# A change to a kernel

A Trainium2 kernel in raw Bass. Each change is traced through the code before it is run; then its result is given, and at the end why.

## The inputs

The reference program's inputs, by name, type and shape:

~~~text
L0_attn_x: float32 [8, 512, 128]
L0_attn_qkv_w: float32 [384, 128]
L0_attn_qkv_b: float32 [384]
L0_attn_proj_w: float32 [128, 128]
L0_attn_proj_b: float32 [128]
L0_ffn_Wqkv: float32 [6, 128, 3072]
L0_ffn_q_scale: float32 [6, 64]
L0_ffn_k_scale: float32 [6, 64]
L0_ffn_Wo: float32 [6, 1024, 128]
L0_ffn_ln_g: float32 [6, 128]
L0_ffn_ln_b: float32 [6, 128]
L0_ffn_W1: float32 [6, 128, 682]
L0_ffn_b1: float32 [6, 682]
L0_ffn_W2: float32 [6, 341, 128]
L0_ffn_b2: float32 [6, 128]
~~~

## The kernel

This version passes the check below. Parts that the changes do not touch are left out, as marked.

~~~python
import numpy as np
import concourse.bass as bass
from concourse import mybir
from contextlib import ExitStack
F32 = mybir.dt.float32
BF16 = mybir.dt.bfloat16
ALU = mybir.AluOpType
ACT = mybir.ActivationFunctionType
AX = mybir.AxisListType
D = 128
B = 8
S = 512
T = S // 128
HEADS = 16
LAYERS = 6
HD = D // HEADS
A_SCALE = 1.0 / float(np.sqrt(HD))
ROWS = 64
WD = 64
INNER = HEADS * WD
WIN = 32
# ... lines 22 to 25 left out
FF = 341
FC = [128, 128, FF - 256]
EPS = 1e-5
NVEC = 9
def flat(ap):
    return ap.rearrange("p a b -> p (a b)")
def program(nc, xT, a_wT, a_b, a_pT, a_pb, a_rope, win_rope, masks, ident_in,
            wqkv, wo, w1, w2, vecs, qk_scale, outT):
    ctx = ExitStack()
    with ctx:
        def sem(name):
            return ctx.enter_context(nc.semaphore(name))
# ... lines 38 to 41 left out
        x1 = sb(ctx, "x1", [128, B, S])
        xres = sb(ctx, "xres", [128, B + 1, S])
        xn = sb(ctx, "xn", [128, B, S])
        ident = sb(ctx, "ident", [128, 128])
# ... lines 46 to 68 left out
        def alone(engine):
            engine.sem_inc(waited, 1)
        def ln_copy(act, src, b0, shift):
            for k in range(2):
                if shift:
                    act.activation(ln_x[0:64, k, :], src[0:64, b0 + k, :], ACT.Copy)
                    act.activation(ln_x[64:128, k, 1:S], src[64:128, b0 + k, 0:S - 1], ACT.Copy).then_inc(ln_x_ready, 1)
                else:
                    act.activation(ln_x[:, k, :], src[:, b0 + k, :], ACT.Copy).then_inc(ln_x_ready, 1)
# ... lines 78 to 100 left out
        def ln_finish(dve, dst, b0, v, gain=None, bias=None):
# ... lines 102 to 107 left out
            if gain is not None:
                for k in range(2):
                    dve.wait_ge(ln_n_ready, v + k + 1 - 2 * B)
                    dve.tensor_scalar(dst[:, b0 + k, :], ln_n[:, k, :], gain, bias, ALU.mult, ALU.add).then_inc(ln_done, 1)
            dve.wait_ge(ln_done, v + 2)
            alone(dve)
# ... lines 114 to 125 left out
        part = ExitStack()
# ... lines 127 to 129 left out
        w_proj_a = sb(part, "w_proj_a", [128, D])
        bias_proj = sb(part, "bias_proj", [128, 1])
# ... lines 132 to 134 left out
        rot_a = sb(part, "rot_a", [128, T, 2 * D])
        rot_b = sb(part, "rot_b", [128, T, 2 * D])
        rest = sb(part, "rest", [128, T, 2 * D])
        qk_st = sb(part, "qk_st", [128, 2, T * HEADS, ROWS], BF16)
        qkT = sb(part, "qkT", [128, 2, 2, HEADS // 2, S], BF16)
        v_a = sb(part, "v_a", [128, 2, T, HEADS, 32])
# ... lines 141 to 143 left out
        mx_T = sb(part, "mx_T", [24, S], BF16)
        pT_a = [sb(part, f"pT_a{k}", [128, 4, S - 128 * k]) for k in range(T)]
        o_a = sb(part, "o_a", [128, 2, S])
        rs_a = sb(part, "rs_a", [128, T, 4])
        ao_t = sb(part, "ao_t", [128, T, D])
        ao_a = sb(part, "ao_a", [128, S])
        s1_psum = ps(part, "s1_psum", [128, 2, S])
        s2_psum = ps(part, "s2_psum", [128, 2, S])
        o_psum = ps(part, "o_psum", [128, 2, S])
        tr_psum = ps(part, "tr_psum", [128, 2, S], BF16)
        m_psum = ps(part, "m_psum", [128, S])
# ... lines 155 to 158 left out
        a_v = sem("a_v")
        a_rota = sem("a_rota")
        a_rotb = sem("a_rotb")
        a_rope_done = sem("a_rope_done")
# ... lines 163 to 168 stand in the diff
        s1_done = sem("s1_done")
        max_done = sem("max_done")
        mx_step = sem("mx_step")
        mt_in = sem("mt_in")
        s2_done = sem("s2_done")
        p_ready = sem("p_ready")
        pv_a = sem("pv_a")
        o_read = sem("o_read")
        ot_a = sem("ot_a")
        rs_ready = sem("rs_ready")
        ao_ready = sem("ao_ready")
        aot_done = sem("aot_done")
        aot_read = sem("aot_read")
        a_out = sem("a_out")
        a_done = sem("a_done")
        UNITS1 = [(0, [0, 1, 2, 3])] + [(1, [0, 1]), (1, [2, 3])] + [(j, [e]) for j in (2, 3) for e in range(4)]
        UNITS2 = [(k, [e]) for k in (0, 1) for e in range(4)] + [(2, [0, 1]), (2, [2, 3])] + [(3, [0, 1, 2, 3])]
        NQ = len(UNITS1)
        NU = 4 * NQ
        LAST = {3: 0, 7: 1, 9: 2, 10: 3}
        def unit(units, p):
            quad = p // NQ
            return (quad // 2, (quad + (units is UNITS2)) % 2) + units[p % NQ]
        Q_PARTS = (slice(0, 3), slice(4, 6), slice(3, 4))
        K_PARTS = (slice(2, 5), slice(1, 6, 4), slice(0, 1))
        MROW = 6 * HD
        def st_part(i, n):
            return qk_st[:, i, :, 0:MROW].rearrange("p t (r d) -> p t r d", d=HD)[:, :, (Q_PARTS, K_PARTS)[i][n], :]
        def by_head(tile, i):
            return tile[:, :, :].rearrange("p j (h d) -> p j h d", d=HD)[:, :, HEADS * i:HEADS * i + HEADS, :]
        def spread(ap, reps):
            return ap.unsqueeze(3).broadcast_to([128, T, HEADS, reps, HD])
        def places(ap):
            return ap.rearrange("p (j h) r d -> p j h r d", h=HEADS)
        def since(engine, semaphore, value):
# ... lines 204 to 222 stand in the diff
                sp.dma_start(x1[:, :, :], xT).then_inc(x_in, 16)
                sp.dma_start(ident[:, :], ident_in).then_inc(const_in, 16)
                sp.dma_start(mask_f[:, :], masks).then_inc(const_in, 16)
                sp.dma_start(w_qkv_a[:, :], a_wT).then_inc(const_in, 16)
                sp.dma_start(bias_a[:, :], a_b.partition_broadcast(128)).then_inc(const_in, 16)
# ... lines 228 to 241 stand in the diff
                pool.memset(mean_w[:, :], 1.0 / D).then_inc(const_ready, 1)
                pool.memset(eps_col[:, :], EPS).then_inc(const_ready, 1)
                pool.memset(v_a[:, :, :, :, :], 1.0).then_inc(const_ready, 1)
                pool.memset(qk_st[:, 0, :, :], 0.0).then_inc(const_ready, 1)
                pool.memset(qk_st[:, 1, :, :], -1.0).then_inc(const_ready, 1)
                pool.wait_ge(const_in, 7 * 16)
# ... lines 248 to 254 stand in the diff
                        pool.tensor_copy(v_a[:, 1 - parity, :, :, 0:HD],
                                         qkv_a[:, :, 2 * D:3 * D].rearrange("p j (h d) -> p j h d", d=HD)).then_inc(a_v, 1)
                    if prep:
                        s = t + 2
                        half = HD // 2
                        qk = qkv_a[:, :, 0:2 * D].rearrange("p j (h d) -> p j h d", d=HD)
                        ra = rot_a[:, :, :].rearrange("p j (h d) -> p j h d", d=HD)
                        rb = rot_b[:, :, :].rearrange("p j (h d) -> p j h d", d=HD)
                        def table(i, lo, hi):
                            return rope_a[:, :, i, lo:hi].unsqueeze(2).broadcast_to([128, T, 2 * HEADS, hi - lo])
                        pool.wait_ge(a_qkv, 4 * s + 4)
                        since(pool, parts_ready, 2 * s)
                        alone(pool)
                        pool.tensor_tensor(ra, qk, table(0, 0, HD), ALU.mult).then_inc(a_rota, 1)
                        pool.tensor_tensor(rb[:, :, :, 0:half], qk[:, :, :, half:HD], table(1, half, HD), ALU.mult).then_inc(a_rotb, 1)
                        pool.tensor_tensor(rb[:, :, :, half:HD], qk[:, :, :, 0:half], table(1, 0, half), ALU.mult).then_inc(a_rotb, 1)
                        pool.wait_ge(a_rota, s + 1)
# ... lines 272 to 278 stand in the diff
                            pool.tensor_tensor(by_head(rest, i), by_head(rot_a, i),
                                               places(st_part(i, 0))[:, :, :, 0, :], ALU.subtract).then_inc(rest_ready, 1)
                        pool.wait_ge(rest_ready, 2 * s + 2)
# ... lines 282 to 289 stand in the diff
                                               places(st_part(i, 1))[:, :, :, 0, :], ALU.subtract).then_inc(parts_ready, 1)
                slots(pool, slot)
            @block.scalar
            def _(act):
                act.wait_ge(x_in, 16)
                act.wait_ge(const_ready, 7)
                with act.Fori(0, B // 2) as pair:
# ... lines 297 to 357 stand in the diff
                    b0 = pair * 2
                    ln_scalar(act, x1, b0, b0 + B, ln_bank)
            @block.tensor
            def _(pe):
                pe.wait_ge(const_in, 7 * 16)
                pe.wait_ge(const_ready, 7)
                with pe.Fori(0, B // 2) as pair:
# ... lines 365 to 395 stand in the diff
                        if one:
                            for i, e in enumerate(es1):
                                ins = nc.tensor.matmul(s1_psum[:, p % 2, w1 * i + w1 - 128:w1 * i + w1], ident_bf[:, :],
                                                       mask_bf[:, 0:128], start=False, stop=e == es1[-1])
                            ins.then_inc(s1_done, 1)
                        if two:
                            for i, e in enumerate(es2):
# ... lines 403 to 420 stand in the diff
                        pe.wait_ge(o_read, 4 * t + quad + 3)
                        if quad == 0 and prep:
                            pe.wait_ge(a_qkv, 4 * (t + 3))
                        elif quad == 0:
                            pe.wait_ge(a_done, t + 1)
                        else:
                            pe.wait_ge(ao_ready, 4 * t + quad + 4)
                        alone(pe)
                        for j in range(T):
                            ins = nc.tensor.transpose(m_psum[:, 128 * j:128 * j + 128], o_a[:, quad % 2, 128 * j:128 * j + 128],
                                                      ident[:, :])
                        ins.then_inc(ot_a, 1)
                    def fill(at, n, g):
                        since(pe, tr_read, fills + at)
                        alone(pe)
                        pr = 4 * g + 2 * (n % 2)
                        for c in range(2):
                            for j in range(T):
                                r = HEADS * j + 2 * (pr + c)
                                ins = nc.tensor.transpose(tr_psum[:, c, 128 * j:128 * j + 128],
# ... lines 441 to 448 stand in the diff
                        ins.then_inc(tr_done, 1)
                    def project(j):
                        if j == 0:
                            pe.wait_ge(a_x, t + 3)
                            since(pe, a_done, t + 1)
                        else:
                            pe.wait_ge(a_qkv, 4 * (t + 2) + j)
# ... lines 456 to 500 stand in the diff
                    b0 = pair * 2
                    ln_tensor(pe, b0 + B, ln_bank)
            @block.vector
            def _(dve):
# ... lines 505 to 507 left out
                with dve.Fori(0, B // 2) as pair:
                    b0 = pair * 2
                    ln_vector(dve, xn, b0, b0, ln_bank)
                dve.sem_inc(a_done, 1)
                dve.sem_inc(ao_ready, 4)
                dve.sem_inc(o_read, 2)
# ... lines 514 to 536 stand in the diff
                        if step % 2 == 0:
                            src = m if step == 0 else rest4
                            ins = dve.tensor_copy(parts[:, :, :, step // 2, :], src)
                        else:
                            src = m if step == 1 else rest4
                            ins = dve.tensor_tensor(rest4, src, parts[:, :, :, step // 2, :], ALU.subtract)
                        ins.then_inc(mx_step, 1)
                    def normalise(quad):
                        g, par = quad // 2, (quad + 1) % 2
                        dve.wait_ge(ot_a, 4 * t + quad + 3)
                        dve.wait_ge(ao_ready, 4 * t + quad + 4)
                        alone(dve)
                        o = m_psum[:, :].rearrange("p (j e d) -> p j e d", j=T, e=4)
                        dve.reciprocal(rs_a[:, :, :], o[:, :, :, HD]).then_inc(rs_ready, 1)
                        dve.wait_ge(rs_ready, 4 * t + quad + 1)
                        alone(dve)
# ... lines 553 to 582 stand in the diff
                    ln_vector(dve, xres, b0, b0 + B, ln_bank)
        part.close()
        part = ExitStack()
# ... lines 586 to 662 left out
        HW = HALF * WD
# ... lines 664 to 673 left out
        def stream(engine, l, step):
            for st in range(STEPS):
                step(HEAD, 0, l * B, st)
            with engine.Fori(1, B) as b:
                for st in range(STEPS):
                    step(BODY, b, l * B + b, st)
            for st in range(LAG):
                step(TAIL, B, l * B + B, st)
        with nc.Block() as block:
            @block.sync
            def _(sp):
                sp.dma_start(rope_base[:, :, :], win_rope).then_inc(base_in, 16)
                with sp.Fori(0, LAYERS) as l:
                    sp.wait_ge(attn_done, l * (B * T) + 1)
                    sp.dma_start(w_qkv[:, :], wqkv[l, :, :]).then_inc(attn_w_in, 16)
                    sp.dma_start(w_o[:, :, :], wo[l, :, :, :]).then_inc(attn_w_in, 16)
                    sp.dma_start(scale_bc[:, :], qk_scale[l, :].partition_broadcast(128)).then_inc(attn_w_in, 16)
                    sp.wait_ge(ffn_done, l * B + B)
                    sp.dma_start(vec[:, :], vecs[l, :, :]).then_inc(ffn_w_in, 16)
                    sp.dma_start(w_1[:, :], w1[l, :, :]).then_inc(ffn_w_in, 16)
                    sp.dma_start(w_2[:, :, :], w2[l, :, :, :]).then_inc(ffn_w_in, 16)
                with sp.Fori(0, B) as b:
                    sp.wait_ge(fin, b + 1)
                    sp.dma_start(outT[:, b, :], x1[:, b, :]).then_inc(out_done, 16)
                sp.wait_ge(out_done, 16 * B)
            @block.gpsimd
            def _(pool):
# ... lines 701 to 707 left out
                with pool.Fori(0, LAYERS) as l:
# ... lines 709 to 711 left out
                    with pool.Fori(0, B) as b:
                        base = (l * B + b) * STEPS
                        for i in range(STEPS):
# ... lines 715 to 717 left out
                            pool.tensor_tensor(flat(rots[:, k, :, :]), flat(rota[:, k, :, :]), flat(rotb[:, k, :, :]),
                                               ALU.add).then_inc(rots_ready, 1)
                            pool.wait_ge(ss_ready, n + 1)
                            alone(pool)
# ... lines 722 to 725 left out
            def _(act):
# ... lines 727 to 729 left out
                def copy_proj(base, i, q):
                    act.wait_ge(proj_done, 4 * (base + i) + q + 1)
                    dst = raw[:, i % 2, q, :] if q < 2 else flat(v_t[:, i % 4, 2 * q - 4:2 * q - 2, :])
                    act.activation(dst, pj_psum[:, q % 2, :], ACT.Copy).then_inc(proj_read, 1)
                def squares(base, i):
                    n = base + i
                    act.wait_ge(proj_read, 4 * n + 4)
                    act.activation(flat(sq[:, i % 2, :, :]), flat(raw[:, i % 2, :, :]), ACT.Square).then_inc(sq_ready, 1)
                def copy_t(base, i, q):
# ... lines 739 to 741 left out
                    act.activation(dst, t_psum[:, :].rearrange("p (c t) -> p c t", c=4), ACT.Copy).then_inc(t_read, 1)
                def exponentials(base, i):
                    act.wait_ge(sub_ready, base + i + 1)
                    act.activation(flat(pe_[:, i % 2, :, :]), flat(pr[:, i % 2, :, :]), ACT.Exp).then_inc(exp_ready, 1)
                def copy_pt(base, i):
                    act.wait_ge(pt_done, base + i + 1)
                    act.activation(pT[:, i % 2, :], t_psum[:, :], ACT.Copy).then_inc(pt_read, 1)
                def copy_ot(base, i):
                    act.wait_ge(ot_done, base + i + 1)
                    act.activation(flat(oT[:, i % 2, :, :]), ow_psum[:, :], ACT.Copy).then_inc(ot_read, 1)
                def copy_xs(b, j):
                    to = WIN + 128 * j
                    lo = 0 if j else 1
                    act.activation(xs[0:64, to:to + 128], xres[0:64, b, 128 * j:128 * j + 128], ACT.Copy)
                    act.activation(xs[64:128, to + lo:to + 128], xres[64:128, b, 128 * j + lo - 1:128 * j + 127],
                                   ACT.Copy).then_inc(xs_ready, 1)
                def step(mode, b, u, st):
                    def run(stage, lag, *more):
                        if runs(mode, st, lag):
                            _, v, i = place(b, u, st, lag)
# ... lines 762 to 803 left out
            def _(pe):
                pe.wait_ge(pad_zero, 5)
                pe.wait_ge(ln_done, 2 * B)
                def proj(base, i, q):
# ... lines 808 to 810 left out
                    if q < 2:
                        at = WIN + 128 * j
                        ins = nc.tensor.matmul(pj_psum[:, q, :], xs[:, at:at + 128], w_qkv[:, col:col + HW],
                                               start=True, stop=True)
                    else:
                        for w in (2 * q - 4, 2 * q - 3):
                            at = 128 * j + WIN * w
                            for par in range(2):
                                cols = w_qkv[:, col:col + HW].rearrange("p (c r d) -> p r c d", r=2, d=WD)[:, par, :, :]
                                to = 256 * (w % 2)
                                ins = nc.tensor.matmul(pj_psum[64 * par:64 * par + 64, q % 2, to:to + 256],
                                                       xs[:, at:at + 64], cols, start=True, stop=True)
                    ins.then_inc(proj_done, 1)
                def t_qk(base, i, q):
# ... lines 825 to 829 left out
                    for c in range(4):
                        ins = nc.tensor.transpose(t_psum[:, 128 * c:128 * c + 128],
                                                  qkn[:, i % 2, q, 128 * c:128 * c + 128], ident[:, :])
                    ins.then_inc(t_done, 1)
                def scores(base, i):
                    j, g = i // 2, i % 2
                    pe.wait_ge(t_read, 2 * (base + i) + 2)
                    first = 128 + (0 if j == 0 else 256)
                    for par in range(2):
                        nc.tensor.matmul(s_psum[:, par, 0:256], ident_bf[:, :], mask_bf[:, first:first + 256],
                                         start=True, stop=False)
                    for par in range(2):
                        r = slice(64 * par, 64 * par + 64)
                        for c in range(4):
                            for w in range(4):
                                ins = nc.tensor.matmul(s_psum[32 * w:32 * w + 32, par, 64 * c:64 * c + 64],
                                                       qT[r, i % 2, c, 32 * w:32 * w + 32],
                                                       kT[r, 4 * g + c, 128 * j + 32 * w:128 * j + 32 * w + 64],
                                                       start=False, stop=c == 3)
                    ins.then_inc(s_done, 1)
                def t_p(base, i):
                    pe.wait_ge(exp_ready, base + i + 1)
                    for c in range(4):
                        ins = nc.tensor.transpose(t_psum[:, 128 * c:128 * c + 128],
                                                  flat(pe_[:, i % 2, 2 * c:2 * c + 2, :]), ident[:, :])
                    ins.then_inc(pt_done, 1)
                def values(base, i, par):
                    n = base + i
                    pe.wait_ge(pt_read, n + 1)
                    pe.wait_ge(proj_read, 4 * n + 6)
                    alone(pe)
                    r = slice(64 * par, 64 * par + 64)
                    for c in range(4):
                        for w in range(4):
                            ins = nc.tensor.matmul(ov_psum[32 * w:32 * w + 32, par, 64 * c:64 * c + 64],
                                                   pT[r, i % 2, 128 * c + 32 * w:128 * c + 32 * w + 32],
                                                   v_t[r, i % 4, w, 64 * c:64 * c + 64], start=True, stop=True)
                    if par:
                        ins.then_inc(pv_done, 1)
# ... lines 869 to 1066 left out
    scale = base[None, :] ** ((t - f(S // 2)) / f(WIN // 2))[:, None]
    c, s = np.cos(ang), np.sin(ang)
    rows = []
# ... lines 1070 to 1112 left out
~~~

## The check

Each version is built for the chip and then run in the instruction-level simulator with its race detector on. The run must end, and the outputs must be finite and agree with the reference within bounds. A version can fail by a data race, a semaphore race, a deadlock, NaN or inf, wrong values, a read of memory that it has not written, or a refusal by the build. The simulator fills memory that was never written with NaN and refuses most reads of bytes that still belong to an earlier tile.

## Change 1, to the kernel above

~~~diff
--- before.py
+++ after.py
@@ -163,6 +163,7 @@
         part1_ready = sem("part1_ready")
         rest_ready = sem("rest_ready")
         part2_ready = sem("part2_ready")
+        part2_again = sem("part2_again")
         parts_ready = sem("parts_ready")
         tr_done = sem("tr_done")
         tr_read = sem("tr_read")
@@ -204,19 +205,29 @@
             if not (isinstance(value, int) and value < 1):
                 engine.wait_ge(semaphore, value)
         def fills_before(t):
-            return 0 if isinstance(t, int) and t < -1 else 10 * t + 14
+            if isinstance(t, int) and t < 0:
+                return (0, 4)[t + 2]
+            if isinstance(t, int) and t == B - 1:
+                return 10 * t + 9
+            return 10 * t + 13
         def slots(engine, slot):
-            slot(-2, 0, True, False, False)
-            slot(-1, 1, True, True, False)
+            slot(-2, 0, (True, False, False), (True, False))
+            slot(-1, 1, (True, True, False), (True, True))
             with engine.Fori(0, B // 2 - 1) as pair:
-                slot(pair * 2, 0, True, True, True)
-                slot(pair * 2 + 1, 1, True, True, True)
-            slot(B - 2, 0, False, True, True)
-            slot(B - 1, 1, False, False, True)
-        FILL_AT = (1, 3, 5, 7)
-        PROJ_AT = (2, 4, 6, 8)
+                slot(pair * 2, 0, (True, True, True), (True, True))
+                slot(pair * 2 + 1, 1, (True, True, True), (True, True))
+            slot(B - 2, 0, (False, True, True), (False, True))
+            slot(B - 1, 1, (False, False, True), (False, False))
+        HEAD_UNITS = 13
+        PROJ_AT = (13, 14, 16, 17)
+        LAST_MAXIMA_AT = 13
+        FILL_AT = (14, 16, 18, 20)
         MAXIMA_AT = NU // 2 + 7
-        PART1_AT = 20
+        PART1_AT = 26
+        PART2_AT = 33
+        LAST_FILL_AT = (37, 39, 41, 43)
+        OUT_AT = 7
+        OUT_T_AT, PROJ_OUT_AT = NU + 9, NU + 11
         with nc.Block() as block:
             @block.sync
             def _(sp):
@@ -228,14 +239,18 @@
                 sp.dma_start(w_proj_a[:, :], a_pT).then_inc(const_in, 16)
                 sp.dma_start(bias_proj[:, :], a_pb).then_inc(const_in, 16)
                 sp.dma_start(rope_a[:, :, :, :], a_rope).then_inc(const_in, 16)
-                def slot(t, parity, prep, one, two):
+                def slot(t, parity, now, after):
+                    _, one, two = now
+                    def place_maxima(at, buf, g):
+                        sp.wait_ge(tr_read, fills_before(t) + at + 1)
+                        for par in range(2):
+                            r = ROWS * par + MROW
+                            sp.dma_start(qkT[r:r + 3, buf, 0, 4 * g:4 * g + 4, :],
+                                         mx_T[12 * par:12 * par + 12, :]).then_inc(mt_in, 16)
+                    if two:
+                        place_maxima(0, parity, 1)
                     if one:
-                        for g in range(2):
-                            sp.wait_ge(tr_read, fills_before(t) + (5, 9 if prep else 6)[g])
-                            for par in range(2):
-                                r = 64 * par + MROW
-                                sp.dma_start(qkT[r:r + 3, 1 - parity, 0, 4 * g:4 * g + 4, :],
-                                             mx_T[12 * par:12 * par + 12, :]).then_inc(mt_in, 16)
+                        place_maxima(two + 4, 1 - parity, 0)
                 slots(sp, slot)
             @block.gpsimd
             def _(pool):
@@ -248,7 +263,8 @@
                 pool.tensor_copy(ident_bf[:, :], ident[:, :]).then_inc(const_ready, 1)
                 pool.tensor_copy(mask_bf[:, :], mask_f[:, :]).then_inc(const_ready, 1)
                 pool.wait_ge(const_ready, 7)
-                def slot(t, parity, prep, one, two):
+                def slot(t, parity, now, after):
+                    prep, one, two = now
                     if one:
                         pool.wait_ge(ao_ready, 4 * t + 4)
                         alone(pool)
@@ -272,7 +288,7 @@
                         pool.wait_ge(a_rotb, 2 * s + 2)
                         alone(pool)
                         pool.tensor_tensor(rot_a[:, :, :], rot_a[:, :, :], rot_b[:, :, :], ALU.add).then_inc(a_rope_done, 1)
-                        pool.wait_ge(part1_ready, 2 * s + 2)
+                        pool.wait_ge(part1_ready, 6 * s + 2)
                         pool.wait_ge(a_rope_done, s + 1)
                         alone(pool)
                         for i in range(2):
@@ -282,8 +298,7 @@
                         alone(pool)
                         for i in range(2):
                             pool.tensor_copy(places(st_part(i, 1))[:, :, :, 0, :], by_head(rest, i)).then_inc(part2_ready, 1)
-                            pool.tensor_copy(places(st_part(i, 1))[:, :, :, 1, :], by_head(rest, i)).then_inc(part2_ready, 1)
-                        pool.wait_ge(part2_ready, 4 * s + 4)
+                        pool.wait_ge(part2_ready, 2 * s + 2)
                         alone(pool)
                         for i in range(2):
                             pool.tensor_tensor(places(st_part(i, 2))[:, :, :, 0, :], by_head(rest, i),
@@ -297,61 +312,69 @@
                     b0 = pair * 2
                     ln_scalar(act, x1, b0, b0, ln_bank)
                 act.wait_ge(ln_done, B)
-                def slot(t, parity, prep, one, two):
+                def slot(t, parity, now, after):
+                    prep, one, two = now
                     fills = fills_before(t)
-                    late = 5 * one
                     def read_fill(at, n, buf, g):
                         act.wait_ge(tr_done, fills + at + 1)
                         pr = 4 * g + 2 * (n % 2)
                         act.activation(qkT[:, buf, n // 2, pr:pr + 2, :], tr_psum[:, :, :], ACT.Copy).then_inc(tr_read, 1)
-                    def read_maxima(g):
-                        act.wait_ge(tr_done, fills + (5, 9 if prep else 6)[g])
-                        since(act, mt_in, 32 * (2 * t + 2 + g))
+                    def read_maxima(at, before):
+                        act.wait_ge(tr_done, fills + at + 1)
+                        since(act, mt_in, 32 * before)
                         act.activation(mx_T[:, :], tr_psum[0:24, 0, :], ACT.Copy).then_inc(tr_read, 1)
-                    def read_output(quad):
-                        act.wait_ge(pv_a, 16 * t + 4 * quad + 8)
-                        act.wait_ge(ot_a, 4 * t + quad + 1)
+                    def read_output(u, quad):
+                        act.wait_ge(pv_a, 16 * t + 16 * u + 4 * quad + 8)
+                        act.wait_ge(ot_a, 4 * t + 4 * u + quad + 1)
                         alone(act)
                         act.activation(o_a[:, quad % 2, :], o_psum[:, quad % 2, :], ACT.Copy).then_inc(o_read, 1)
+                    def exponentials(u, p):
+                        _, _, k, es = unit(UNITS2, p)
+                        n, w, quad = len(es), 128 * (T - k), p // NQ
+                        act.wait_ge(s2_done, t * NU + (u * NU + p + 1))
+                        act.wait_ge(pv_a, 16 * t + (16 * u + 4 * quad + k + 1))
+                        alone(act)
+                        act.activation(flat(pT_a[k][:, es[0]:es[0] + n, :]), s2_psum[:, p % 2, 0:n * w], ACT.Exp,
+                                       scale=A_SCALE).then_inc(p_ready, 1)
+                    def first_parts(i, r):
+                        if i == 0 and r == 0:
+                            act.wait_ge(a_rope_done, t + 3)
+                            alone(act)
+                        act.activation(places(st_part(i, 0))[:, :, :, r, :], by_head(rot_a, i), ACT.Copy).then_inc(part1_ready, 1)
                     if prep:
                         since(act, a_proj, 4 * (t + 2))
                         alone(act)
                         act.activation(xa[:, :], xn[:, t + 2, :], ACT.Copy).then_inc(a_x, 1)
-                    for p in range(NU):
-                        if two:
-                            _, _, k, es = unit(UNITS2, p)
-                            n, w, quad = len(es), 128 * (T - k), p // NQ
-                            if quad and p % NQ == 2:
-                                read_output(quad - 1)
-                            act.wait_ge(s2_done, t * NU + p + 1)
-                            act.wait_ge(pv_a, 16 * t + 4 * quad + k + 1)
+                    for P in range(HEAD_UNITS, NU + HEAD_UNITS):
+                        u, p = P // NU, P % NU
+                        if two and P == LAST_MAXIMA_AT:
+                            read_maxima(0, 2 * t + 1)
+                        if one and P - 1 in FILL_AT:
+                            n = FILL_AT.index(P - 1)
+                            read_fill(two + n, n, 1 - parity, 1)
+                        if one and P == MAXIMA_AT + 1:
+                            read_maxima(two + 4, 2 * t + 2)
+                        if prep and P - 1 in LAST_FILL_AT:
+                            n = LAST_FILL_AT.index(P - 1)
+                            read_fill(two + 5 * one + n, n, parity, 0)
+                        if (two, after[1])[u]:
+                            exponentials(u, p)
+                        if two and P >= NQ + 1 and P % NQ == 1:
+                            read_output(0, P // NQ - 1)
+                        if prep and PART1_AT <= P < PART1_AT + 4:
+                            r = P - PART1_AT - 1
+                            if P == PART1_AT:
+                                first_parts(0, 0)
+                                first_parts(1, 0)
+                            elif r < 2:
+                                first_parts(r, 1)
+                            else:
+                                first_parts(0, 2)
+                                first_parts(1, 2)
+                        if two and P == OUT_T_AT + 1:
+                            act.wait_ge(aot_done, t + 1)
                             alone(act)
-                            act.activation(flat(pT_a[k][:, es[0]:es[0] + n, :]), s2_psum[:, p % 2, 0:n * w], ACT.Exp,
-                                           scale=A_SCALE).then_inc(p_ready, 1)
-                        if one and p - 1 in FILL_AT:
-                            n = FILL_AT.index(p - 1)
-                            read_fill(n, n, 1 - parity, 1)
-                        if one and p == MAXIMA_AT + 1:
-                            read_maxima(0)
-                        if prep and p == PART1_AT:
-                            act.wait_ge(a_rope_done, t + 3)
-                            alone(act)
-                            for i in range(2):
-                                for r in range(3):
-                                    ins = act.activation(places(st_part(i, 0))[:, :, :, r, :], by_head(rot_a, i), ACT.Copy)
-                                ins.then_inc(part1_ready, 1)
-                    if prep:
-                        for n in range(3):
-                            read_fill(late + n, n, parity, 0)
-                    if one:
-                        read_maxima(1)
-                    if two:
-                        read_output(3)
-                    if prep:
-                        read_fill(late + 3 + one, 3, parity, 0)
-                    if two:
-                        act.wait_ge(aot_done, t + 1)
-                        act.activation(ao_a[:, :], m_psum[:, :], ACT.Copy).then_inc(aot_read, 1)
+                            act.activation(ao_a[:, :], m_psum[:, :], ACT.Copy).then_inc(aot_read, 1)
                 slots(act, slot)
                 act.wait_ge(a_done, B + 1)
                 with act.Fori(0, B // 2) as pair:
@@ -365,31 +388,34 @@
                     b0 = pair * 2
                     ln_tensor(pe, b0, ln_bank)
                 pe.wait_ge(ln_done, B)
-                def slot(t, parity, prep, one, two):
-                    fills, late = fills_before(t), 5 * one
+                def slot(t, parity, now, after):
+                    prep, one, two = now
+                    fills = fills_before(t)
                     def rows(par):
                         return slice(ROWS * par, ROWS * par + ROWS)
-                    def scores(p):
+                    def scores(u, p):
+                        one, two = (now[1:], after)[u]
+                        par = (parity + u) % 2
                         if one:
                             g1, par1, j, es1 = unit(UNITS1, p)
                             w1 = 128 * (j + 1)
                             if p % (2 * NQ) == 0:
-                                since(pe, tr_read, fills + 4 * g1)
-                            since(pe, max_done, t * NU + (NU + p - 1))
+                                since(pe, tr_read, fills + (two + 4 if g1 else slot_fills))
+                            since(pe, max_done, t * NU + (u * NU + NU + p - 1))
                         if two:
                             g2, par2, k, es2 = unit(UNITS2, p)
                             w2 = 128 * (T - k)
                             if p % (2 * NQ) == 0:
-                                pe.wait_ge(mt_in, 32 * (2 * t + g2 + 1))
-                            pe.wait_ge(p_ready, t * NU + p + 1)
+                                pe.wait_ge(mt_in, 64 * t + (64 * u + 32 * g2 + 32))
+                            pe.wait_ge(p_ready, t * NU + (u * NU + p + 1))
                         alone(pe)
                         if one:
-                            q, k_ = (qkT[rows(par1), 1 - parity, i, :, :] for i in range(2))
+                            q, k_ = (qkT[rows(par1), 1 - par, i, :, :] for i in range(2))
                             for i, e in enumerate(es1):
                                 nc.tensor.matmul(s1_psum[:, p % 2, w1 * i:w1 * i + w1], q[:, 4 * g1 + e, 128 * j:128 * j + 128],
                                                  k_[:, 4 * g1 + e, 0:w1], start=i == 0, stop=False)
                         if two:
-                            q, k_ = (qkT[rows(par2), parity, i, :, :] for i in range(2))
+                            q, k_ = (qkT[rows(par2), par, i, :, :] for i in range(2))
                             for i, e in enumerate(es2):
                                 nc.tensor.matmul(s2_psum[:, p % 2, w2 * i:w2 * i + w2], k_[:, 4 * g2 + e, 128 * k:128 * k + 128],
                                                  q[:, 4 * g2 + e, 128 * k:S], start=i == 0, stop=False)
@@ -403,18 +429,18 @@
                                 ins = nc.tensor.matmul(s2_psum[:, p % 2, w2 * i:w2 * i + 128], mask_bf[:, 0:128],
                                                        ident_bf[:, :], start=False, stop=e == es2[-1])
                             ins.then_inc(s2_done, 1)
-                    def values(last):
+                    def values(u, last):
                         quad, k = last // NQ, LAST[last % NQ]
                         g, par = quad // 2, (quad + 1) % 2
                         if quad == 0 and k == 0:
-                            pe.wait_ge(a_v, t + 1)
+                            pe.wait_ge(a_v, t + (u + 1))
                         if k == 0:
-                            pe.wait_ge(o_read, 4 * t + quad + 1)
-                        pe.wait_ge(p_ready, t * NU + last + 3)
+                            pe.wait_ge(o_read, 4 * t + (4 * u + quad + 1))
+                        pe.wait_ge(p_ready, t * NU + (u * NU + last + 3))
                         alone(pe)
                         for e in range(4):
                             ins = nc.tensor.matmul(o_psum[32 * e:32 * e + 32, quad % 2, 128 * k:S],
-                                                   v_a[:, parity, k, 8 * g + 2 * e + par, :], pT_a[k][:, e, :],
+                                                   v_a[:, (parity + u) % 2, k, 8 * g + 2 * e + par, :], pT_a[k][:, e, :],
                                                    start=k == 0, stop=k == T - 1)
                         ins.then_inc(pv_a, 1)
                     def output(quad):
@@ -441,8 +467,8 @@
                                                           qk_st[:, n // 2, r:r + 2, :], ident_bf[:, :])
                         ins.then_inc(tr_done, 1)
                     def transpose_maxima(g):
-                        since(pe, tr_read, fills + (4, 8 if prep else 5)[g])
-                        pe.wait_ge(mx_step, 5 * (2 * t + g + 3))
+                        since(pe, tr_read, fills + (0 if g else two + 4))
+                        pe.wait_ge(mx_step, 10 * t + (10 if g else 15))
                         alone(pe)
                         for j in range(T):
                             ins = nc.tensor.transpose(tr_psum[0:24, 0, 128 * j:128 * j + 128], mx_st[:, j, :], ident_bf[:, :])
@@ -456,45 +482,42 @@
                         alone(pe)
                         nc.tensor.matmul(m_psum[:, 0:3 * D], xa[:, 128 * j:128 * j + 128], w_qkv_a[:, :],
                                          start=True, stop=True).then_inc(a_proj, 1)
-                    for p in range(NU):
-                        if one or two:
-                            scores(p)
-                        if two and p >= 2 and (p - 2) % NQ in LAST:
-                            values(p - 2)
-                        if two and p >= NQ and p % NQ == 4:
-                            output(p // NQ - 1)
-                        if one and p in FILL_AT:
-                            fill(FILL_AT.index(p), FILL_AT.index(p), 1)
-                        if prep and p in PROJ_AT:
-                            project(PROJ_AT.index(p))
-                        if one and p == MAXIMA_AT:
+                    slot_fills = two + 5 * one + 4 * prep
+                    for P in range(HEAD_UNITS, NU + HEAD_UNITS):
+                        u, p = P // NU, P % NU
+                        if any((now[1:], after)[u]):
+                            scores(u, p)
+                        v, last = (P - 2) // NU, (P - 2) % NU
+                        if (two, after[1])[v] and last % NQ in LAST:
+                            values(v, last)
+                        if prep and P in PROJ_AT:
+                            project(PROJ_AT.index(P))
+                        if two and P >= NQ + OUT_AT and P % NQ == OUT_AT:
+                            output(P // NQ - 1)
+                        if two and P == LAST_MAXIMA_AT:
+                            transpose_maxima(1)
+                        if one and P in FILL_AT:
+                            n = FILL_AT.index(P)
+                            fill(two + n, n, 1)
+                        if one and P == MAXIMA_AT:
                             transpose_maxima(0)
-                    if prep:
-                        pe.wait_ge(parts_ready, 2 * (t + 3))
-                        fill(late + 0, 0, 0)
-                    if two:
-                        values(NU - 2)
-                    if prep:
-                        fill(late + 1, 1, 0)
-                    if two:
-                        values(NU - 1)
-                    if prep:
-                        fill(late + 2, 2, 0)
-                    if one:
-                        transpose_maxima(1)
-                    if two:
-                        output(3)
-                    if prep:
-                        fill(late + 3 + one, 3, 0)
-                    if two:
-                        pe.wait_ge(ao_ready, 4 * t + 8)
-                        alone(pe)
-                        for j in range(T):
-                            ins = nc.tensor.transpose(m_psum[:, 128 * j:128 * j + 128], ao_t[:, j, :], ident[:, :])
-                        ins.then_inc(aot_done, 1)
-                        pe.wait_ge(aot_read, t + 1)
-                        alone(pe)
-                        nc.tensor.matmul(m_psum[:, :], w_proj_a[:, :], ao_a[:, :], start=True, stop=True).then_inc(a_out, 1)
+                        if prep and P in LAST_FILL_AT:
+                            n = LAST_FILL_AT.index(P)
+                            if n == 0:
+                                pe.wait_ge(parts_ready, 2 * t + 6)
+                                pe.wait_ge(part1_ready, 6 * t + 18)
+                                pe.wait_ge(part2_again, 2 * t + 6)
+                            fill(two + 5 * one + n, n, 0)
+                        if two and P == OUT_T_AT:
+                            pe.wait_ge(ao_ready, 4 * t + 8)
+                            alone(pe)
+                            for j in range(T):
+                                ins = nc.tensor.transpose(m_psum[:, 128 * j:128 * j + 128], ao_t[:, j, :], ident[:, :])
+                            ins.then_inc(aot_done, 1)
+                        if two and P == PROJ_OUT_AT:
+                            pe.wait_ge(aot_read, t + 1)
+                            alone(pe)
+                            nc.tensor.matmul(m_psum[:, :], w_proj_a[:, :], ao_a[:, :], start=True, stop=True).then_inc(a_out, 1)
                 slots(pe, slot)
                 pe.wait_ge(a_done, B + 1)
                 with pe.Fori(0, B // 2) as pair:
@@ -514,23 +537,31 @@
                 dve.sem_inc(ot_a, 2)
                 dve.sem_inc(p_ready, 2)
                 dve.sem_inc(pv_a, 4)
-                def slot(t, parity, prep, one, two):
-                    def maximum(p):
+                def slot(t, parity, now, after):
+                    prep, one, two = now
+                    def maximum(u, p):
                         g, par, j, es = unit(UNITS1, p)
                         n, w = len(es), 128 * (j + 1)
-                        dve.wait_ge(s1_done, t * NU + (NU + p + 1))
+                        dve.wait_ge(s1_done, t * NU + (u * NU + NU + p + 1))
+                        if p % (2 * NQ) == 0:
+                            since(dve, mx_step, 10 * t + (10 * u + 5 * g + 5))
                         alone(dve)
                         at = 4 * par + es[0]
                         dve.tensor_reduce(mx_a[:, g, j, at:at + n], s1_psum[:, p % 2, 0:n * w].rearrange("p (e w) -> p e w", w=w),
                                           AX.X, ALU.max).then_inc(max_done, 1)
-                    def split_maxima(g, step):
-                        n = 2 * t + 2 + g
+                    def split_maxima(u, g, step):
+                        n = 2 * t + 2 * u + g
                         m = mx_a[:, g, :, :].rearrange("p j (a e) -> p j a e", e=4)
                         rest4 = mx_rest[:, :, :].rearrange("p j (a e) -> p j a e", e=4)
                         parts = mx_st[:, :, :].rearrange("p j (a c e) -> p j a c e", a=2, c=3)
                         if step == 0:
-                            since(dve, tr_done, fills_before(t) + (-1, 5)[g])
-                            dve.wait_ge(max_done, (t + 1) * NU + 2 * NQ * (g + 1))
+                            if g == 0:
+                                since(dve, tr_done, fills_before(t) + two)
+                            elif not (isinstance(t, int) and t == -1):
+                                dve.wait_ge(tr_done, fills_before(t) + two + 4 * one + 1)
+                            else:
+                                dve.wait_ge(tr_done, fills_before(t) + 5)
+                            dve.wait_ge(max_done, t * NU + (u * NU + 2 * NQ * (g + 1)))
                         else:
                             dve.wait_ge(mx_step, 5 * n + step)
                         alone(dve)
@@ -553,30 +584,34 @@
                         dst = ao_t[:, :, 64 * g:64 * g + 64].rearrange("p j (e a d) -> p j e a d", a=2, d=HD)[:, :, :, par, :]
                         dve.tensor_tensor(dst, o[:, :, :, 0:HD], rs_a[:, :, :].unsqueeze(3).broadcast_to([128, T, 4, HD]),
                                           ALU.mult).then_inc(ao_ready, 1)
-                    since(dve, mx_step, 5 * (2 * t + 2))
-                    for p in range(NU):
-                        if two and p >= NQ and p % NQ == 5:
-                            normalise(p // NQ - 1)
-                        if one:
-                            maximum(p)
-                            if 0 <= p - 2 * NQ < 5:
-                                split_maxima(0, p - 2 * NQ)
-                        if prep and p - 1 in PROJ_AT:
-                            j = PROJ_AT.index(p - 1)
+                    for P in range(HEAD_UNITS, NU + HEAD_UNITS):
+                        u, p = P // NU, P % NU
+                        if two and P > NQ + OUT_AT and P % NQ == OUT_AT + 1:
+                            normalise(P // NQ - 1)
+                        if (one, after[0])[u]:
+                            maximum(u, p)
+                        if after[1] and 0 <= P - NU - 1 < 5:
+                            split_maxima(1, 1, P - NU - 1)
+                        if one and 0 <= P - 2 * NQ < 5:
+                            split_maxima(1, 0, P - 2 * NQ)
+                        if prep and P in PROJ_AT:
+                            j = PROJ_AT.index(P)
                             if j == 0:
                                 since(dve, a_v, t + 2)
                             dve.wait_ge(a_proj, 4 * (t + 2) + j + 1)
                             alone(dve)
                             dve.tensor_tensor(qkv_a[:, j, :], m_psum[:, 0:3 * D], bias_a[:, :], ALU.add).then_inc(a_qkv, 1)
-                    if one:
-                        for step in range(5):
-                            split_maxima(1, step)
-                    if two:
-                        normalise(3)
-                        dve.wait_ge(a_out, t + 1)
-                        alone(dve)
-                        dve.scalar_tensor_tensor(x1[:, t, :], m_psum[:, :], bias_proj[:, :], x1[:, t, :],
-                                                 ALU.add, ALU.add).then_inc(a_done, 1)
+                        if prep and P == PART2_AT:
+                            dve.wait_ge(part2_ready, 2 * t + 6)
+                            alone(dve)
+                            for i in range(2):
+                                part = places(st_part(i, 1))
+                                dve.tensor_copy(part[:, :, :, 1, :], part[:, :, :, 0, :]).then_inc(part2_again, 1)
+                        if two and P == PROJ_OUT_AT:
+                            dve.wait_ge(a_out, t + 1)
+                            alone(dve)
+                            dve.scalar_tensor_tensor(x1[:, t, :], m_psum[:, :], bias_proj[:, :], x1[:, t, :],
+                                                     ALU.add, ALU.add).then_inc(a_done, 1)
                 slots(dve, slot)
                 with dve.Fori(0, B // 2) as pair:
                     b0 = pair * 2
~~~

### Trace

1. Hunks in order.
- New semaphore `part2_again`.
- `fills_before` gets new constants. `slots` passes `now` and `after` tuples. The loops become `for P in range(HEAD_UNITS, NU + HEAD_UNITS)`, and the `*_AT` constants move.
- SP: `place_maxima` writes `qkT` rows from `mx_T` and increments `mt_in`.
- Pool: waits `part1_ready` at `6 * s + 2`, and no longer makes the second copy of part 1.
- ACT: `read_fill`, `read_maxima`, `read_output(u, quad)`, `exponentials` and `first_parts` are placed by P.
- PE: `scores`, `values`, `output`, fills, maxima transposes, projection and the output transpose are placed by P. They use `s1_psum`, `s2_psum`, `o_psum`, `tr_psum` and `m_psum`.
- DVE: `maximum(u, p)`, `split_maxima(u, g, step)`, the part 1 second copy, `normalise` and the residual add.

2. Sizes. `UNITS1` has 1 + 2 + 8 = 11 entries, so `NQ` = 11 and `NU` = 44. P runs 13 to 56. P 13..43 is u = 0 and P 44..56 is u = 1 with p 0..12. A batch's first 13 units therefore run in the slot before it.

3. Do the `tr_psum` counts agree? A slot makes `two + 5 * one + 4 * prep` uses. Slot -2 makes 4, slot -1 makes 9 (total 13), slots 0..5 make 10 each (73), and slot 6 makes 6 (79). `fills_before` gives 0, 4, 13, 10t+13, then 73 for t = 6 and 10·7+9 = 79 for t = 7. PE order is P 13, then 14/16/18/20, then 29, then 37/39/41/43. ACT reads at 13, 15/17/19/21, 30, 38/40/42/44 in the same sequence. The last read, at ACT P = 44, stands before `exponentials(1, 0)`, so PE's `scores(1, 0)` wait on `fills + slot_fills` can be met. The counts hold.

4. Are the maxima ordered? In slot -1, `split_maxima(1, 0, ...)` has n = 0 and waits `max_done` ≥ -44+44+22 = 22, which is the first two quads of batch 0. At P 45..49, n = 1 and the wait is 44. `transpose_maxima(0)` waits `mx_step` ≥ 5, and slot 0's `transpose_maxima(1)` waits 10. For `mx_st`, the g = 1 overwrite in slot -1 waits `tr_done` ≥ 4+5 = 9, which is the g = 0 transpose. `mx_a` is guarded by `since(dve, mx_step, 10 * t + (10 * u + 5 * g + 5))`; with t = 0, u = 0, g = 1 that is 10, exactly the previous g = 1 split. `mt_in` needs 32 for batch 0's g = 0 and 64 for g = 1, and SP places them in that order. No fault here.

5. Does Pool overwrite `rot_a` too soon now that it waits for only 2 of the 6 `part1_ready` increments? ACT still reads `rot_a` at P 27..29. Pool's next write waits `a_qkv` ≥ 4s+4, which comes from DVE after PE's `project`. PE had already waited `part1_ready` ≥ `6 * t + 18` at P = 37 of the earlier slot, so the chain orders it. `part2_again` gains 2 per slot; the first wait, at t = -2, is 2·(-2)+6 = 2. DVE's copy waits `part2_ready` ≥ 2, when both r = 0 copies are in place. The next overwrite of that source follows the same PE wait through `a_qkv`.

6. Are `s1_psum` and `s2_psum` recycled properly across the slot seam? Slot -2 at P = 44 makes DVE wait `s1_done` ≥ -88+44+44+1 = 1. Slot -1 at P = 13 waits -44+0+44+14 = 14. Slot -1's u = 1 scores wait `p_ready` ≥ 1 for p = 0 and 3 for p = 2, against the initial `dve.sem_inc(p_ready, 2)`. Both alternate two halves, and 44 is even, so parity carries over. Consistent.

7. Is every output quad read out of `o_psum`? PE's `output` runs where `P % NQ == OUT_AT`: P = 18, 29, 40, 51, for quads 0, 1, 2, 3. ACT's line is `if two and P >= NQ + 1 and P % NQ == 1:` with `read_output(0, P // NQ - 1)`. The values of P in 13..56 with remainder 1 are 23, 34, 45, 56, giving quads 1, 2, 3, 4. Quad 0 would need P = 12, which is below the range.

8. Could quad 4 stand for the next batch's quad 0? At P = 56, `read_output(0, 4)` waits `pv_a` ≥ 16t+24 and `ot_a` ≥ 4t+5, and uses index `4 % 2` = 0. Those are the numbers of quad 0 of batch t+1, whose `values(1, 10)` PE issues at P = 56. So for slots 0..6 this does the next batch's quad 0. The condition, however, is `two` of the current slot.

9. The first trip. Slot -1 has `now` = (True, True, False), so `two` is False, while `after` = (True, True). PE runs scores and values for batch 0's quad 0 there, and ACT runs its exponentials, but at P = 56 ACT skips `read_output`. `o_read` is incremented only by `dve.sem_inc(o_read, 2)` and by `read_output`, so it enters slot 0 at 2.

10. Slot 0, t = 0. At PE P = 16, `values(0, 14)` opens quad 1 and waits `o_read` ≥ 0+0+1+1 = 2, which is met. At P = 18 PE issues `scores(0, 18)`, finishes `project` (last at 17), and calls `output(0)`: `pe.wait_ge(o_read, 4 * t + quad + 3)` is 3, while the semaphore is 2.

11. Can ACT reach a `read_output` while PE waits? ACT's next one is at P = 23. Before it, `exponentials(0, 19)` at P = 19 waits `s2_done` ≥ 20, and `scores(0, 19)` is behind PE's blocked wait. ACT's queue is in order, so it stops at P = 19. DVE stops at `normalise(0)`, which needs `ot_a` from that same output, and Pool and SP do not increment `o_read`. PE waits for ACT and ACT waits for PE. The ACT slot body is printed whole, so no unseen line supplies the read.

12. The tail repeats the slip the other way. In slot 7 `two` is True, so `read_output(0, 4)` waits `pv_a` ≥ 16·7+24 = 136. The total is 4 + 16·8 = 132, which is also never met. The `u` argument, always 0 here, is not used to reach the next batch.

13. Are there earlier races? In slot -1 Pool writes `v_a[1 - parity]` = buffer 0, and `values(1, 0)` reads `(1 + 1) % 2` = 0 after `a_v` ≥ 1. The overwrites of `m_psum` in slot 0 up to step 10's block are ordered by `a_qkv`, for `project(0)` through `parts_ready`. Nothing found before the block in step 10.

14. Weighing. The fault is certain on every schedule and is met in slot 0 at P = 18: batch 0's quad 0 is never read, because the call is gated on `two` rather than on what follows. The tail fault comes later. The forecast is a deadlock between PE and ACT.

Verdict before the run: it deadlocks (chance of passing: 3 in 100).

### Result

The version deadlocked.

~~~text
DeadlockException: Deadlock detected!
simulate(): machine quiescent with 6 timeline(s) still parked — deadlock:
  Core 0: PE waits for ACT, ACT waits for PE.
  The program has branches, so an instruction said to be still to come may never run.
  Core 0: PE is stuck at I-2332 (RegisterAlu, just before kernel.py:456): o_read (Sem134) is 2 and must be >= 3. ACT I-547 (Activation, kernel.py:330) would add 1, but comes 24 instructions after I-497, where ACT is stuck; 15 more instructions would add to it.
  Core 0: ACT is stuck at I-497 (Activation, kernel.py:321): tr_done (Sem125) is 16 and must be >= 17. PE I-2218 (Matmult, kernel.py:474) adds 1 on each pass of its loop, and PE is stuck in that loop at I-2332; 26 more instructions would add to it.
  Core 0: DVE is stuck at I-5130 (RegisterAlu, just before kernel.py:581): ot_a (Sem135) is 2 and must be >= 3. PE I-2338 (Matmult, kernel.py:456) would add 1, but comes 5 instructions after I-2332, where PE is stuck; 15 more instructions would add to it.
  Core 0: SP is stuck at I-80 (DMACopy, kernel.py:248): tr_read (Sem126) is 16 and must be >= 19. ACT I-441 (Activation, kernel.py:325) adds 1 on each pass of its loop, and ACT is stuck in that loop at I-497; 26 more instructions would add to it.
  Core 0: PL is stuck at I-208 (EventSemaphore, just before kernel.py:295): part1_ready (Sem120) is 12 and must be >= 14. ACT I-572 (Activation, kernel.py:343) would add 1, but comes 37 instructions after I-497, where ACT is stuck; 11 more instructions would add to it.
~~~

## Trying a fix

Steps 7 to 10 found it: `o_read` 2 against 3 is `output(0)` in slot 0. ACT's 17 is 13 + 3 + 1, `read_fill` at P = 19, just before step 11's exponential. The read must take its unit and gate from P - 2, as `values` does, mending step 12's tail too.

~~~diff
--- before.py
+++ after.py
@@ -360,6 +360,7 @@
                         if (two, after[1])[u]:
                             exponentials(u, p)
-                        if two and P >= NQ + 1 and P % NQ == 1:
-                            read_output(0, P // NQ - 1)
+                        v, last = (P - 2) // NU, (P - 2) % NU
+                        if (two, after[1])[v] and last % NQ == NQ - 1:
+                            read_output(v, last // NQ)
                         if prep and PART1_AT <= P < PART1_AT + 4:
                             r = P - PART1_AT - 1
~~~

Slot -1 now reads quad 0 at P = 56, waiting for `pv_a` 8 and `ot_a` 1, so `o_read` reaches 3 before slot 0's `output(0)`. P = 23, 34 and 45 still read quads 1 to 3, and slot 7 reads nothing at P = 56. The `tr_psum`, maxima and `m_psum` counts agree when recounted across the seams. The remaining risk is a race that the deadlock hid, perhaps through a left-out line; a pass is likely. Chance of passing: 88 in 100.

The patched version passed the check.

The passing run confirms that every quad is read out and that no race was hidden behind the stop, in the simulator only, since the patched version was not run on a chip. The patch cures the fault: the skipped read is made, the early start of the next batch stays, and slot -1 gains no wait but the read's own two, on `pv_a` and `ot_a`. The one hunk mends slot 7's tail as well; nothing of the change is given up.

## Why change 1 failed

The rule comes from the code: only `dve.sem_inc(o_read, 2)` and ACT's `read_output` raise `o_read`, so each quad that PE produces needs its own read, guarded by the batch that it belongs to. Before the change a batch's four quads and their reads lay in one slot, under one `two`.

A chip would hang too (not run): the Trainium skill's page on debugging hangs names an unsatisfiable set of semaphore waits as a cause.

The trace in hindsight. The forecast of a deadlock was right, and steps 7, 9 and 10 decided it. Step 11 is incomplete: it stops ACT at `exponentials(0, 19)`, but `read_fill` stands earlier in the same P, and ACT parks there. Step 13 writes `values(1, 0)` for a call that the code first makes as `values(1, 3)`, since 0 is not in `LAST`. Step 12's second fault is real by count, but the failing run never reached it; the patched version lacks it, because `after[1]` is False in the last slot. The order argued in steps 4 to 6 and 13 rests on the passing run, since the first one stopped too early to test it in full.

To carry over. When a software pipeline's work is moved into the previous slot, check that each consumer's guard follows the batch it serves (here `after` for the moved part and `now` for the rest), and count the semaphore on the first and last slots.
